# A change to a kernel

A Trainium2 kernel in Tile. Each change is traced through the code before it is run; then its result is given, and at the end why.

## The inputs

The reference program's inputs, by name, type and shape:

~~~text
x: float32 [1, 256, 512]
ctx_1024: float32 [1, 25088, 512]
L0_xattn_Wq: float32 [128, 512]
L0_xattn_bq: float32 [128]
L0_xattn_Wk: float32 [128, 512]
L0_xattn_bk: float32 [128]
L0_xattn_Wv: float32 [512, 512]
L0_xattn_bv: float32 [512]
L0_attn_w_q: float32 [1024, 512]
L0_attn_w_kv: float32 [128, 512]
L0_attn_w_out: float32 [512, 1024]
L0_attn_ln_g: float32 [512]
L0_attn_ln_b: float32 [512]
L0_attn_lno_g: float32 [512]
L0_attn_lno_b: float32 [512]
L0_ffn_gate_w: float32 [512, 64]
L0_ffn_shared_gate_w: float32 [512, 1]
L0_ffn_shared_gate_up_w: float32 [512, 2048]
L0_ffn_shared_down_w: float32 [1024, 512]
L0_ffn_expert_gate_up_w: float32 [64, 512, 512]
L0_ffn_expert_down_w: float32 [64, 256, 512]
~~~

## The kernel

This version passes the check below. Parts that the changes do not touch are left out, as marked.

~~~python
import math
from contextlib import ExitStack
import concourse.bass as bass
import concourse.tile as tile
from concourse import mybir
from concourse.masks import make_identity
from concourse._compat import with_exitstack
F32 = mybir.dt.float32
BF16 = mybir.dt.bfloat16
AF = mybir.ActivationFunctionType
ALU = mybir.AluOpType
AX = mybir.AxisListType
P = 128
EPS = 1e-5
# ... lines 15 to 17 left out
def tile_perceiver_layer(
    ctx: ExitStack,
# ... lines 20 to 22 left out
    wqT: bass.AP,
    bq: bass.AP,
    wkT: bass.AP,
    bk: bass.AP,
    wvT: bass.AP,
    bv: bass.AP,
    a_wqT: bass.AP,
    a_wkvT: bass.AP,
    a_woutT: bass.AP,
    ln_g: bass.AP,
    ln_b: bass.AP,
    lno_g: bass.AP,
    lno_b: bass.AP,
    gate_w: bass.AP,
    sgate_w: bass.AP,
    s_gate_up: bass.AP,
    s_down: bass.AP,
    e_gate_up: bass.AP,
    e_down: bass.AP,
    out: bass.AP,
):
    nc = tc.nc
    T, D = x.shape
    S = context.shape[0]
    QK = wqT.shape[1]
    INNER = a_wqT.shape[1]
    DH = a_wkvT.shape[1] // 2
    H = INNER // DH
    E = gate_w.shape[1]
    I = e_down.shape[1]
    IS = s_down.shape[0]
    NT = T // P
    ND = D // P
    NI = I // P
    J = 3
    HEAD = S % (J * P)
    G = 1 + S // (J * P)
    NE = INNER // P
    TOPK = 8
    assert HEAD == P
    const = ctx.enter_context(tc.tile_pool(name="const", bufs=1))
    act = ctx.enter_context(tc.tile_pool(name="act", bufs=1))
    work = ctx.enter_context(tc.tile_pool(name="work", bufs=2))
    small = ctx.enter_context(tc.tile_pool(name="small", bufs=4))
    cross = ExitStack()
    cpool = cross.enter_context(tc.tile_pool(name="cpool", bufs=2))
    psum = ctx.enter_context(tc.tile_pool(name="psum", bufs=1, space=bass.MemoryType.PSUM))
    pacc = cross.enter_context(tc.tile_pool(name="pacc", bufs=6, space=bass.MemoryType.PSUM))
    def keys_bank(name):
        return psum.tile([P, 512], F32, tag="keys", name=name)
    def scores_bank(name):
        return psum.tile([P, 512], F32, tag="scores", name=name)
    def sum_bank(name):
        return pacc.tile([P, 512], F32, tag="acc", name=name)
# ... lines 77 to 82 stand in the diff
        return t
    def rows(src):
        return src.rearrange("(c p) f -> p c f", p=P)
    NA = 4
    R = P // NA
    ctx_tiles = {}
    quarter_tiles = {}
    def blocks_of(g):
        return range(J) if g > 0 else (1,)
    def tokens_of(g):
        lo = HEAD + (g - 1) * J * P if g > 0 else 0
        return context[lo : lo + len(blocks_of(g)) * P, :]
    def load_quarters(g):
        q = cpool.tile([P, J * P // R, D // NA], F32, tag="quarters", name=f"quarters_{g}", bufs=3)
        for a in range(NA):
            nc.sync.dma_start(
                q[a * R : (a + 1) * R, :, :],
                tokens_of(g).rearrange("(b i) (a d) -> a i b d", i=R, a=NA)[a],
            )
        quarter_tiles[g] = q
    def load_context(g):
        t = cpool.tile([P, J, D], F32, tag="ctx", name=f"ctx_{g}", bufs=5)
        blocks = blocks_of(g)
        nc.sync.dma_start(
            t[:, blocks[0] : blocks[-1] + 1, :],
            tokens_of(g).rearrange("(j p) d -> p j d", p=P),
        )
# ... lines 110 to 131 stand in the diff
        def fetch(behind, parts=parts):
            for to, src in parts:
                first_ = to(t)[(slice(0, 1),) * len(shape)].rearrange(flat)
                nc.gpsimd.tensor_copy(first_, behind)
                nc.sync.dma_start(to(t), src)
        if halves:
            half = len(parts) // 2
            return t, [
                lambda behind, some=some: fetch(behind, some)
                for some in (parts[:half], parts[half:])
            ]
        return t, fetch
    def all_of(src):
        return (lambda t: t), src
    def by_chunks(src):
        return [
            ((lambda t, c=c: t[:, c : c + 1, :]), src[c * P : (c + 1) * P, :].unsqueeze(1)) for c in range(ND)
        ]
    wvT_sb, fetch_wv = later("wvT", [P, ND, D], *by_chunks(wvT))
    bv_sb, fetch_bv = later("bv", [P, D], all_of(bv[0].partition_broadcast(P)))
    a_wqT_sb, fetch_aq = later("a_wqT", [P, ND, INNER], *by_chunks(a_wqT), halves=True)
    a_wkv_sb, fetch_akv = later("a_wkv", [P, ND, 2 * DH], all_of(rows(a_wkvT)))
    a_wout_sb, fetch_aout = later(
        "a_wout",
        [P, NE, D],
        *(
            ((lambda t, i=i: t[:, i : i + NE // 2, :]), rows(a_woutT)[:, i : i + NE // 2, :])
            for i in (0, NE // 2)
        ),
        halves=True,
    )
    ln_g_sb, fetch_lng = later("ln_g", [P, ND], all_of(ln_g))
    ln_b_sb, fetch_lnb = later("ln_b", [P, ND], all_of(ln_b))
    lno_g_sb, fetch_lnog = later("lno_g", [P, D], all_of(lno_g.partition_broadcast(P)))
    lno_b_sb, fetch_lnob = later("lno_b", [P, D], all_of(lno_b.partition_broadcast(P)))
    gates_sb, fetch_gates = later(
        "gates",
        [P, ND, E + 1],
        ((lambda t: t[:, :, 0:E]), rows(gate_w)),
        ((lambda t: t[:, :, E : E + 1]), rows(sgate_w)),
    )
    in_group = {
        24: [fetch_wv],
        27: [fetch_aq[0]],
        30: [fetch_aq[1]],
        33: [fetch_bv, fetch_akv, fetch_lng, fetch_lnb],
        36: [fetch_aout[0]],
        39: [fetch_aout[1]],
        42: [fetch_lnog, fetch_lnob, fetch_gates],
    }
    def keep_warm(*widths):
        pi = keys_bank("pi")
        for n in widths:
            in_turn(
                nc.tensor.matmul(
                    pi[:, 0:n], lhsT=idle_sb[:, 0:P], rhs=idle_sb[:, 0:n], start=True, stop=True
                )
# ... lines 189 to 196 stand in the diff
    nc.gpsimd.iota(ramp_i, pattern=[[1, E]], base=0, channel_multiplier=0)
    ramp_sb = const.tile([1, E], F32, tag="ramp", name="ramp_sb")
    nc.gpsimd.tensor_copy(ramp_sb, ramp_i)
    number_i = const.tile([E, 1], mybir.dt.int32, tag="number_i", name="number_i")
    nc.gpsimd.iota(number_i, pattern=[[0, 1]], base=0, channel_multiplier=1)
    number_sb = const.tile([E, 1], F32, tag="number", name="number_sb")
    nc.gpsimd.tensor_copy(number_sb, number_i)
    onesrow_sb = const.tile([1, E], BF16, tag="onesrow", name="onesrow_sb")
    nc.vector.memset(onesrow_sb, 1.0)
    slot_i = const.tile([P, T], mybir.dt.int32, tag="slot_i", name="slot_i")
    nc.gpsimd.iota(slot_i, pattern=[[1, T]], base=0, channel_multiplier=0)
    slot_sb = const.tile([P, T], F32, tag="slot", name="slot_sb")
    nc.gpsimd.tensor_copy(slot_sb, slot_i)
    token_n = const.tile([P, NT], mybir.dt.int32, tag="token_n", name="token_n")
    nc.gpsimd.iota(token_n, pattern=[[P, NT]], base=0, channel_multiplier=1)
    tokens_sb = const.tile([P, NT], BF16, tag="tokens", name="tokens_sb")
    const.tile([P, 16], F32, tag="spacer", name="spacer")
    nc.gpsimd.tensor_copy(tokens_sb, token_n)
    tri = const.tile([P, 2, P], F32, tag="tri", name="tri")
    nc.gpsimd.memset(tri, 0.0)
    nc.gpsimd.affine_select(
        out=tri,
        in_=tri,
        pattern=[[0, 2], [-1, P]],
        compare_op=ALU.is_ge,
        fill=NEG,
        base=0,
        channel_multiplier=1,
    )
    eps2_sb = const.tile([P, 1], F32, tag="eps2", name="eps2_sb")
    nc.vector.memset(eps2_sb, EPS * EPS)
    def moments(src, nm, twice=False):
        st = small.tile([P, 6], F32, tag="st", name=f"st_{nm}")
        in_turn(nc.vector.bn_stats(st, src))
        mv = small.tile([P, 2], F32, tag="mv", name=f"mv_{nm}")
        in_turn(nc.vector.bn_aggr(mv, st))
        sd = small.tile([P, 1], F32, tag="sd", name=f"sd_{nm}")
        if twice:
            in_turn(nc.scalar.activation(sd, mv[:, 1:2], AF.Sqrt, bias=eps2_sb, scale=1.0 + EPS))
        else:
            in_turn(nc.scalar.activation(sd, mv[:, 1:2], AF.Sqrt, bias=eps_sb))
        rs = small.tile([P, 1], F32, tag="rs", name=f"rs_{nm}")
        return mv[:, 0:1], sd, rs
    def layernorm(dst, src, nm, twice=False, parts=1):
        mean, sd, rs = moments(src, nm, twice)
        in_turn(nc.vector.reciprocal(rs, sd))
        n = D // parts
        for lo in range(0, D, n):
            in_turn(
                nc.vector.tensor_scalar(
                    dst[:, lo : lo + n], src[:, lo : lo + n], mean, rs, ALU.subtract, ALU.mult
                )
            )
    def transposed_tile(dst, src, t, nm, by_act, g=None, b=None, two=False):
        pt = among_three(f"pt_{nm}_{t}")
        pts = (pt, apart(f"pt_{nm}_{t}_behind")) if two else (pt, pt)
        def turned_chunk(c):
            return pts[c // (ND // 2)][:, c * P : (c + 1) * P]
        for c in range(ND):
            in_turn(nc.tensor.transpose(turned_chunk(c), src[:, t, c * P : (c + 1) * P], ident))
        to = dst[:, :, t * P : (t + 1) * P]
        if g is None:
            for lo, hi, copy in (
                (0, by_act, nc.scalar.copy),
                (by_act, ND, nc.vector.tensor_copy),
            ):
                assert not two or lo * 2 in (0, ND) and hi * 2 in (ND, 2 * ND)
                if lo < hi:
                    whole_bank = pts[lo // (ND // 2)].rearrange("p (c q) -> p c q", c=ND)
                    in_turn(copy(to[:, lo:hi, :], whole_bank[:, lo:hi, :]))
            return
        for c in range(ND):
            if c in by_act:
                in_turn(
                    nc.scalar.activation(
                        to[:, c, :], turned_chunk(c), AF.Identity, bias=b[:, c : c + 1],
                        scale=g[:, c : c + 1],
                    )
                )
            else:
                in_turn(
                    nc.vector.tensor_scalar(
                        to[:, c, :], turned_chunk(c), g[:, c : c + 1], b[:, c : c + 1],
                        ALU.mult, ALU.add,
                    )
                )
    turned_tiles = {}
    def new_turned(g):
        turned_tiles[g] = cpool.tile([P, ND, J * P // R, R], F32, tag="cT", name=f"cT_{g}")
        return turned_tiles[g]
# ... lines 287 to 330 stand in the diff
        return kT
    def scores(g, kT, zT, blocks):
        pz = scores_bank(f"pz_{g}_{blocks[0]}")
        for i, k in enumerate(blocks):
            at = blocks_of(g).index(k) * P
            in_turn(
                nc.tensor.matmul(
                    pz[:, i * T : (i + 1) * T],
                    lhsT=kT[:, at : at + P],
                    rhs=qT,
                    start=True,
                    stop=True,
                )
            )
        in_turn(
            nc.scalar.activation(
                zT[:, blocks[0] : blocks[-1] + 1, :].rearrange("p j t -> p (j t)"),
                pz[:, 0 : len(blocks) * T],
                AF.Sigmoid,
                scale=1.0 / math.sqrt(QK),
            )
        )
    WIDTH = 172
    third_at = (0, 340, 170)
    S_SUMS = """
        s0 a02 + a12
        s1 s0 - a00
        s2 a01 + s0
        s3 a10 - s1
        s4 a11 + s2
        s5 a11 - s3
        s6 s4 - a10
        s7 a00 - a02
        s8 a01 + s5
        s9 a01 + a02
    """
    T_SUMS = """
        t0 b01 + b21
        t2 b00 + t0
        t7 b00 + b01
        t11 b02 - t0
        t12 b11 + t7
        t5 b12 - b22
        t10 t5 - b11
        t6 b11 - b02
        t8 t2 + t4
    """
    T_SUMS_BY_POOL = """
        t1 b10 + b12
        t3 t1 - b22
        t9 b02 + t1
        t4 b20 - t3
    """
    T_COPIES_BY_ACT = "t13 b22, t14 b00"
# ... lines 385 to 435 left out
    def open_products():
        for i, names in enumerate(PRODUCTS):
            held = sum_bank(f"xacc_{i}")
            banks_of_products.append(held)
            at = 0
            for text in names:
                nm = text.split()[0]
                width = (WIDTH if nm in WIDE else WIDTH - 2) + (nm in WITH_ONES)
                product[nm] = (i, slice(at, at + width))
                at += width
            assert at <= 512
    t_tiles = []
    for i in range(2):
        t = cpool.tile([P, NT_SUMS, WIDTH + 2], F32, tag=f"T{i}", name=f"T_{i}", bufs=1)
# ... lines 450 to 452 left out
    class Named:
# ... lines 454 to 457 left out
        def __getitem__(self, nm):
            kind, at = nm[0], nm[1:]
            if kind == "a":
                i, k = int(at[0]), int(at[1])
                return self.z[:, k, i * P : (i + 1) * P]
            if kind == "b":
                lo = third_at[int(at[1])]
                return ctx_tiles[self.g][:, int(at[0]), lo : lo + WIDTH]
            if kind == "s":
                return self.s[:, int(at), :]
            return self.t[:, 10 if nm == "t1" else int(at), :]
    NARROW_T = ("t9", "t13")
    def do_sums(engine, text, named):
        for line in text.strip().splitlines():
            to, x_, op, y_ = line.split()
            o_, a_, b_ = named[to], named[x_], named[y_]
            if to[0] == "t":
                n = WIDTH - 2 if to in NARROW_T else WIDTH
                o_, a_, b_ = o_[:, 0:n], a_[:, 0:n], b_[:, 0:n]
            f = engine.tensor_add if op == "+" else engine.tensor_sub
            in_turn(f(o_, a_, b_))
    def context_sums_aside(g, named):
        if g == 0:
            return
        do_sums(nc.gpsimd, T_SUMS_BY_POOL, named)
        for line in T_COPIES_BY_ACT.split(", "):
            to, x_ = line.split()
            n = WIDTH - 2 if to in NARROW_T else WIDTH
            in_turn(nc.scalar.copy(named[to][:, 0:n], named[x_][:, 0:n]))
    def context_sums(g, named):
        do_sums(nc.vector, FIRST_T_SUMS if g == 0 else T_SUMS, named)
    def query_sums(g, named):
        named.s = cpool.tile([P, NS_SUMS, P], F32, tag="S", name=f"S_{g}")
        do_sums(nc.vector, FIRST_S_SUMS if g == 0 else S_SUMS, named)
    opened = set()
    def values(named, lo=0, hi=15):
        g = named.g
        banks = PRODUCTS if g > 0 else FIRST_PRODUCTS
        made = [
            (i, text.split(), text is banks[i][-1])
            for i in (BANK_ORDER if g < G - 1 else LAST_ORDER)
            for text in banks[i]
        ]
        for i, (nm, lhs, rhs), last in made[lo:hi]:
            cols = product[nm][1]
            n = cols.stop - cols.start
            in_turn(
                nc.tensor.matmul(
                    banks_of_products[i][:, cols],
                    lhsT=named[lhs],
                    rhs=named[rhs][:, 0:n],
                    start=i not in opened,
                    stop=(g == G - 1 and last),
# ... lines 511 to 519 stand in the diff
            nc.vector.tensor_scalar(
# ... lines 521 to 556 stand in the diff
        if g + 3 < G:
            load_quarters(g + 3)
            load_context(g + 3)
        named.z = zT = cpool.tile([P, J, T], F32, tag="zT", name=f"zT_{g}", bufs=3)
        context_sums(g, named)
        blocks = blocks_of(g)
        early, middle = (2, 5) if g == 1 else (0, 4)
        if before is not None:
            values(before, 0, early)
        scores(g, kT, zT, blocks[0:2])
        if before is not None:
            values(before, early, middle)
        if len(blocks) > 2:
            scores(g, kT, zT, blocks[2:3])
        if g + 1 < G:
            kT = keys(g + 1)
        if before is not None:
            values(before, middle)
        query_sums(g, named)
        if BY_PE <= g + 2 < G:
            turn(g + 2)
        for fetch in in_group.get(g, ()):
            fetch(zT[0:1, 0, 0:1])
        before, named = named, Named(g + 1)
        if g + 1 < G:
            context_sums_aside(g + 1, named)
    values(before)
    zc = work.tile([P, NT, D], F32, tag="tok", name="zc")
    held = cpool.tile([P, J, 512], F32, tag="quarters", name="held", bufs=3)
    u = cpool.tile([P, NU_SUMS, WIDTH], F32, tag="u", name="u", bufs=1)
    widths = {}
    for n, (i, parts) in enumerate(HELD.items()):
        for first_, last_ in parts:
            cols = slice(product[first_][1].start, product[last_][1].stop)
            in_turn(nc.scalar.copy(held[:, n, cols], banks_of_products[i][:, cols]))
    def result(nm):
        if nm[0] == "p":
            i, cols = product[nm.rstrip("h")]
            widths[nm] = WIDTH if nm.rstrip("h") in WIDE else WIDTH - 2
            if nm[-1] == "h":
                return held[:, list(HELD).index(i), cols]
            return banks_of_products[i][:, cols]
        if nm[0] == "c":
            at = third_at[int(nm[2])]
            return zc[:, int(nm[1]), at : at + WIDTH]
        return u[:, int(nm[1:]), :]
    for line in RESULTS.strip().splitlines():
        to, x_, op, y_ = line.split()
        a_, b_, o_ = result(x_), result(y_), result(to)
        n = widths[to] = min(widths[x_], widths[y_])
        assert to not in ("c01", "c11") or n == WIDTH
        if to[0] == "c" and to[2] != "1":
            n = WIDTH - 2
        f = nc.vector.tensor_add if op == "+" else nc.vector.tensor_sub
        in_turn(f(o_[:, 0:n], a_[:, 0:n], b_[:, 0:n]))
    rsum = act.tile([P, NT], F32, tag="rsum", name="rsum")
    for t, text in enumerate(SCORE_SUMS):
# ... lines 614 to 619 left out
    zcT = work.tile([P, ND, T], F32, tag="tokT", name="zcT")
    def turn_zc(t, *where):
        for i, bank_of in enumerate(where):
            pt = bank_of(f"pt_zc_{t}_{i}")[:, 0 : 2 * P]
            for k in range(2):
                c = 2 * i + k
                in_turn(
                    nc.tensor.transpose(
                        pt[:, k * P : (k + 1) * P], zc[:, t, c * P : (c + 1) * P], ident
                    )
                )
            pc = pt.rearrange("p (c q) -> p c q", c=2)
            for lo, hi in ((0, 1), (1, 2)) if t == i == 0 else ((0, 2),):
                in_turn(
                    nc.scalar.copy(
                        zcT[:, 2 * i + lo : 2 * i + hi, t * P : (t + 1) * P], pc[:, lo:hi, :]
                    )
                )
    turn_zc(0, sum_bank, keys_bank)
    x1 = act.tile([P, NT, D], F32, tag="x1", name="x1")
    for t in range(NT):
        in_turn(
            nc.vector.scalar_tensor_tensor(
                x_sb[:, t, :], bv_sb, rsum[:, t : t + 1], x_sb[:, t, :], ALU.mult, ALU.add
            )
        )
    an = work.tile([P, NT, D], F32, tag="tok", name="an")
    anT = work.tile([P, ND, T], F32, tag="tokT", name="anT")
    pys = [scores_bank("py_0"), keys_bank("py_1")]
    def project_values(t, chunks, lo=0, hi=D):
# ... lines 650 to 660 left out
    turn_zc(1, sum_bank, sum_bank)
    project_values(0, range(2, ND))
    cross.close()
    late_psum = ctx.enter_context(
        tc.tile_pool(name="late_psum", bufs=1, space=bass.MemoryType.PSUM)
    )
    pairs = ctx.enter_context(tc.tile_pool(name="pairs", bufs=2, space=bass.MemoryType.PSUM))
# ... lines 668 to 683 left out
    project_values(1, range(ND), 0, D // 2)
    project_values(1, range(ND - 1), D // 2, D)
    for t in range(NT):
        if t == 1:
            transposed_tile(anT, an, 0, "an", (0, 1, 3), ln_g_sb, ln_b_sb, two=True)
            project_values(1, range(ND - 1, ND), D // 2, D)
        in_turn(nc.vector.tensor_add(x1[:, t, :], pys[t], x_sb[:, t, :]))
# ... lines 691 to 702 left out
    QUARTERS = {
        k: sum(n for part in ROUNDS for of, n in part if of == k)
        for k in sorted({of for part in ROUNDS for of, _ in part})
# ... lines 706 to 712 left out
    late = ctx.enter_context(tc.tile_pool(name="late", bufs=1))
    dram = ctx.enter_context(tc.tile_pool(name="dram", bufs=1, space=bass.MemoryType.DRAM))
    wpool = ctx.enter_context(tc.tile_pool(name="wpool", bufs=3))
    hidden = ctx.enter_context(tc.tile_pool(name="hidden", bufs=3))
    sums = ctx.enter_context(tc.tile_pool(name="sums", bufs=1))
    heads_end = ExitStack()
    work_b = heads_end.enter_context(tc.tile_pool(name="work_b", bufs=2))
    hpool = heads_end.enter_context(tc.tile_pool(name="hpool", bufs=1))
    def load_shared(k):
        gu = wpool.tile([P, ND, 2 * I], F32, tag="gu", name=f"gu_s{k}")
        dn = wpool.tile([P, NI, D], F32, tag="dn", name=f"dn_s{k}")
        k *= I
        nc.sync.dma_start(gu[:, :, 0:I], rows(s_gate_up)[:, :, k : k + I])
        nc.sync.dma_start(gu[:, :, I : 2 * I], rows(s_gate_up)[:, :, IS + k : IS + k + I])
        to_dn = dn, rows(s_down[k : k + I, :])
# ... lines 728 to 733 left out
    SP, ACT = (nc.sync, mybir.EngineType.SP), (nc.scalar, mybir.EngineType.Activation)
    weights_of_tokens = dram.tile([E + 1, T], F32, tag="weights_of_tokens", name="weights_of_tokens")
    scale_rooms = [
        w.rearrange("p c e -> p (c e)")[:, lo : lo + T]
        for w in (wqT_sb, wkT_sb)
        for lo in range(0, ND * QK, T)
# ... lines 740 to 742 left out
    def load_expert(k, by=SP):
        queue, engine = by
        mark = in_turn if by is SP else lambda ins: ins
        gu = wpool.tile([P, ND, 2 * I], F32, tag="gu", name=f"gu_{k}")
        dn = wpool.tile([P, NI, D], F32, tag="dn", name=f"dn_{k}")
# ... lines 748 to 755 left out
        mark(
            queue.dma_start(
# ... lines 758 to 761 left out
        mark(
            queue.dma_start(dn, e_down[bass.ds(e, 1)].rearrange("o (c p) f -> p (o c) f", p=P))
        )
        if ("e", k) in SEVEN + LAST:
            sc = scales["e", k] = scale_rooms[1 + k % 3]
            mark(queue.dma_start(*spread(sc, bass.ds(e, 1))))
# ... lines 768 to 774 left out
    def weights_block(n, half, k):
        gu, _ = weights[n]
        return gu[:, k * HALVES : (k + 1) * HALVES, half * I : (half + 1) * I]
    def sums_of_weights(n, *which):
        made = halves_of_sums.setdefault(n, {})
        for i in which:
            if i == 3:
                made[i] = weights_block(n, 1, 0)
            else:
                made[i] = sums.tile(
                    [P, HALVES, I], F32, tag="s_gu", name=f"s{i}_gu_{n[0]}{n[1]}", bufs=5
# ... lines 786 to 810 left out
    HALF = D // 2
# ... lines 812 to 819 left out
    def right_sums_for_seven(n, engine=nc.gpsimd):
        _, dn = weights[n]
        t_ = work.tile([P, 4, HALF], F32, tag="tokT", name=f"t_{n[0]}{n[1]}")
# ... lines 823 to 832 left out
    def queries(e, lo=0, hi=T, where=apart, chunks=range(ND), copied=True):
        if chunks[0] == 0:
            begun[e, lo] = where(f"pa_{e}_{lo}")
# ... lines 836 to 846 left out
        if chunks[-1] == ND - 1 and copied:
            queries_copied(e, lo, hi, by_act=e == 0)
    def queries_copied(e, lo=0, hi=T, by_act=True):
        to, src = aq[:, e, lo:hi], begun.pop((e, lo))[:, 0 : hi - lo]
        if by_act:
            in_turn(nc.scalar.activation(to, src, AF.Copy, scale=1.0 / DH))
        else:
            in_turn(nc.vector.tensor_scalar(to, src, 1.0 / DH, None, ALU.mult))
    vT = hpool.tile([P, T], F32, tag="vT", name="vT")
    def keys_and_values(lo, hi):
# ... lines 857 to 867 left out
        in_turn(nc.scalar.copy(kk[0:DH, lo:hi], pkk[0:DH, 0 : hi - lo]))
        in_turn(nc.vector.tensor_copy(kk[DH:P, lo:hi], pkk[0:DH, 0 : hi - lo]))
        in_turn(nc.vector.tensor_copy(vT[DH:P, lo:hi], pkk[DH:P, 0 : hi - lo]))
    def turn_values():
        pv = among_three("pv")
        for t in range(NT):
            in_turn(
                nc.tensor.transpose(
                    pv[:, t * DH : (t + 1) * DH], vT[DH:P, t * P : (t + 1) * P], ident[DH:P, DH:P]
# ... lines 877 to 881 left out
    queries(1, 0, P, where=among_three)
    transposed_tile(anT, an, 1, "an", (0, 1), ln_g_sb, ln_b_sb, two=True)
    warm = small.tile([P, 1], F32, tag="warm", name="warm", bufs=1)
    in_turn(nc.scalar.activation(warm, eps_sb, AF.Exp))
    queries(2, 0, P, where=lambda name: banks(name)[:, 0, :])
    keys_and_values(P, T)
    queries(0, P, T)
    x2 = late.tile([P, NT, D], F32, tag="x2", name="x2")
    xb = hpool.tile([P, NT, D], F32, tag="xb", name="xb")
# ... lines 891 to 906 left out
    def fill(n):
        for _ in range(n):
            project(*fillers.pop(0))
    def scored(e):
        ps = banks(f"ps_{e}")
        parts = []
        for t in range(NT):
            nk = (t + 1) * P
            lo = t * P
            parts.append(ps[:, :, lo : lo + nk])
            for i in range(2):
                half = slice(i * DH, (i + 1) * DH)
                in_turn(
                    nc.tensor.matmul(
                        ps[:, i, lo : lo + nk],
                        lhsT=aq[half, e, t * P : (t + 1) * P],
                        rhs=kk[half, 0:nk],
# ... lines 924 to 927 left out
        scores_of[e] = parts, [], []
    def masked(e):
        parts, maxima, _ = scores_of[e]
        for t, sc in enumerate(parts):
            diagonal = sc[:, :, t * P : (t + 1) * P]
            in_turn(nc.vector.tensor_add(diagonal, diagonal, tri))
        for t, sc in enumerate(parts):
            nmx = small.tile([P, 2], F32, tag="nmx", name=f"nmx_{e}_{t}")
            in_turn(nc.vector.tensor_reduce(nmx, sc, AX.X, ALU.max, negate=True))
            maxima.append(nmx)
    def exponential(e, t):
        parts, maxima, found = scores_of[e]
        nm = f"{e}_{t}"
        pe = work_b.tile([P, 2, (t + 1) * P], F32, tag=f"pe{t}", name=f"pe_{nm}", bufs=3)
        sums = small.tile([P, 2, 1], F32, tag="sums", name=f"sums_{nm}")
        for i in range(2):
            in_turn(
                nc.scalar.activation(
                    pe[:, i, :], parts[t][:, i, :], AF.Exp, bias=maxima[t][:, i : i + 1],
# ... lines 947 to 950 left out
    def divided(e, t):
        pe, sums = scores_of[e][2][t]
        rs = small.tile([P, 2, 1], F32, tag="rsm", name=f"rsm_{e}_{t}")
# ... lines 954 to 961 left out
    def turned(e, where, by_act):
        found = [pe for pe, _ in scores_of.pop(e)[2]]
        done = []
        pts = [where[kt](f"ptp_{e}_{kt}") for kt in range(NT)]
        for t, i, kt in ((0, 0, 0), (0, 1, 0), (1, 0, 0), (1, 0, 1), (1, 1, 0), (1, 1, 1)):
            o = i * (NT - kt) * P + (t - kt) * P
            in_turn(
                nc.tensor.transpose(
                    pts[kt][:, o : o + P], found[t][:, i, kt * P : (kt + 1) * P], ident
                )
            )
        for kt, pt in enumerate(pts):
            n = (NT - kt) * P
            pT = work_b.tile([P, 2, n], F32, tag=f"pT{kt}", name=f"pT_{e}_{kt}")
            to = pT.rearrange("p i q -> p (i q)")
            if kt in by_act:
                in_turn(nc.scalar.copy(to, pt[:, : 2 * n]))
            else:
                in_turn(nc.vector.tensor_copy(to, pt[:, : 2 * n]))
            done.append(pT)
        return done
    def weighted(e, done, *where):
        if len(where) == NT:
            for t in range(NT):
                po = where[t](f"po_{e}_{t}")
# ... lines 987 to 997 left out
                in_turn(nc.scalar.copy(oT[:, e, t * P : (t + 1) * P], po[:, 0:P]))
            return
        po = where[0](f"po_{e}")
        for kt, pT in enumerate(done):
# ... lines 1002 to 1012 left out
    def output_copied(e):
        in_turn(nc.scalar.copy(oT[:, e, :], outputs.pop(e)[:, :T]))
    outputs = {}
    scores_of = {}
    queries(1, P, T, where=among_three)
    turn_values()
    half = ND // 2
    queries_of = (
        ([(2, P, T, keys_bank), (3, 0, T, apart)], [(4, 0, T, third_bank)]),
        ([(5, 0, T, apart)], [(6, 0, T, keys_bank, range(half))]),
        ([(6, 0, T, keys_bank, range(half, ND))], [(7, 0, T, apart)]),
# ... lines 1024 to 1040 left out
        before = (2 * d - 2, 2 * d - 1) if d else ()
        free = apart if d == 2 else keys_bank
# ... lines 1043 to 1085 left out
    fn = work.tile([P, NT, D], F32, tag="tok", name="fn")
    fT = late.tile([P, ND, T], F32, tag="fT", name="fT")
    rows_of_tokens = dram.tile([T, D], F32, tag="rows_of_tokens", name="rows_of_tokens")
    def attended(t):
        mean, sd, rs = moments(pw[t], f"o{t}")
        on = work_b.tile([P, D], F32, tag="on", name=f"on_{t}")
# ... lines 1092 to 1097 left out
        in_turn(
            nc.vector.scalar_tensor_tensor(
                x2[:, t, :], on, rs, xb[:, t, :], ALU.mult, ALU.add
            )
        )
        layernorm(fn[:, t, :], x2[:, t, :], f"f{t}", parts=t + 1)
# ... lines 1104 to 1116 left out
    few = ctx.enter_context(tc.tile_pool(name="few", bufs=1))
# ... lines 1118 to 1121 left out
    def route(t):
# ... lines 1123 to 1133 left out
        lg = small.tile([P, E + 1], F32, tag="lg", name=f"lg_{t}")
        if t == 0:
            in_turn(nc.scalar.copy(lg, pl[:, : E + 1]))
# ... lines 1137 to 1139 left out
    def choose(t):
        lg = pls[t]
        top = small.tile([P, TOPK], F32, tag="top", name=f"top_{t}")
        nc.vector.max(top, lg[:, 0:E])
        rest = small.tile([P, E], F32, tag="rest", name=f"rest_{t}")
# ... lines 1145 to 1147 left out
        ntop = small.tile([P, 1], F32, tag="ntop", name=f"ntop_{t}")
        nc.vector.tensor_scalar(ntop, top[:, 0:1], -1.0, None, ALU.mult)
        ex = small.tile([P, E], F32, tag="ex", name=f"ex_{t}")
        in_turn(nc.scalar.activation(ex, lg[:, 0:E], AF.Exp, bias=ntop))
        nc.vector.tensor_mul(ex, ex, chosen)
        es = small.tile([P, 1], F32, tag="es", name=f"es_{t}")
        nc.vector.tensor_reduce(es, ex, AX.X, ALU.add)
        rs = small.tile([P, 1], F32, tag="res", name=f"res_{t}")
# ... lines 1156 to 1158 left out
    def turn_weights():
        pt = bank("pt_wt")
        for t in range(NT):
            nc.tensor.transpose(pt[0 : E + 1, t * P : (t + 1) * P], wt[:, t, :], ident)
        nc.vector.tensor_copy(wT, pt[0 : E + 1, :T])
        nc.gpsimd.dma_start(weights_of_tokens, wT)
        nc.gpsimd.dma_start(*spread(scale_rooms[0], slice(E, E + 1)))
# ... lines 1166 to 1168 left out
    BOTH = [(half, f) for half in range(2) for f in range(NI)]
    AHEAD = BOTH[:1]
    def gate_up_products(n, halves, lo, hi, mark=lambda ins: ins, parts=BOTH, chunks=range(ND)):
        gu, _ = weights[n]
        for half, f in parts:
            ph = halves[half]
            col = half * I + f * P
# ... lines 1176 to 1185 left out
    def gate_up(n, following=None):
# ... lines 1187 to 1193 left out
        elif n == ("s", 1):
            halves = second
            turn_weights()
            gate_up_products(n, halves, P, T, parts=AHEAD)
            gate_up_products(n, halves, 0, T, parts=BOTH[len(AHEAD) :])
        else:
            halves = [bank(f"ph_{nm}_{half}") for half in range(2)]
# ... lines 1201 to 1221 left out
        for to, x_, y_ in (
            (t1, tokens_block(0, 1), tokens_block(0, 0)),
            (t2, tokens_block(1, 1), t1),
            (t3, tokens_block(1, 1), tokens_block(0, 1)),
            (t4, t2, tokens_block(1, 0)),
        ):
            in_turn(nc.vector.tensor_sub(to, x_, y_))
    def gate_up_by_seven(n, following):
# ... lines 1230 to 1243 left out
        def product(i, lhs, rhs):
            if i % 2 == 0:
                banks_of.append(bank(f"ph_{nm}_{i // 2}"))
# ... lines 1247 to 1271 left out
        in_turn(nc.scalar.copy(m1, p1))
# ... lines 1273 to 1335 left out
    def sums_for_seven(n, hT):
        _, dn = weights[n]
        s_ = hidden.tile([P, 4, P], F32, tag="s", name=f"s_{n[0]}{n[1]}", bufs=2)
# ... lines 1339 to 1349 left out
    def down_by_seven(n, hT):
        _, dn = weights.pop(n)
# ... lines 1352 to 1368 left out
    def add_seven():
        u = work.tile([P, 4, HALF], F32, tag="tokT", name="u_seven")
        p5 = u[:, 0, :]
        nc.scalar.copy(p5, product_of_seven("p5"))
# ... lines 1373 to 1382 left out
    first, second = (
        [pair[:, half, :] for half in range(2)]
# ... lines 1385 to 1398 left out
    WIDE_PARTS = [(t, 0, D) for t in range(NT)]
    LAST_PARTS = WIDE_PARTS[:-1] + [(NT - 1, lo, lo + D // 2) for lo in range(0, D, D // 2)]
    def down(n, hT, parts=WIDE_PARTS):
# ... lines 1402 to 1404 left out
        _, dn = weights.pop(n)
        if n in LAST:
# ... lines 1407 to 1409 left out
            for t, lo, hi in LAST_PARTS:
                pd = bank(f"pd_last_{t}_{lo}")[:, 0 : hi - lo]
# ... lines 1412 to 1426 left out
        for t, lo, hi in parts:
            pd = bank(f"pd_{nm}_{t}_{lo}")[:, 0 : hi - lo]
# ... lines 1429 to 1437 left out
            nc.vector.scalar_tensor_tensor(
                y[:, t, lo:hi], pd, w, y[:, t, lo:hi], ALU.mult, ALU.add
            )
    def run(names, next_, between, last=WIDE_PARTS):
        pending = []
        for i, n in enumerate(names):
# ... lines 1444 to 1459 left out
    def counted():
        pc = bank("pc")
        for t in range(NT):
            nc.tensor.matmul(
                pc[0:1, :E],
# ... lines 1465 to 1470 left out
        nc.vector.scalar_tensor_tensor(key, pc[0:1, :E], float(E), ramp_sb, ALU.mult, ALU.add)
# ... lines 1472 to 1481 left out
        nc.vector.tensor_reduce(nact, wanted, AX.X, ALU.add)
# ... lines 1483 to 1503 left out
    def load_first():
        parts = [load_expert(k) for k in range(3)]
        for what in (0, (9,), (10,), put_off, 1, 0, (11,), 2, (12,), 1, (13,), 2):
# ... lines 1507 to 1510 left out
            else:
                next(parts[what])
# ... lines 1513 to 1537 left out
    few_rows = few.tile([P, NR, D], F32, tag="few_rows", name="few_rows")
    few_turned_rows = {}
    places_of = few.tile([P, NT, NR, P], BF16, tag="of", name="places_of", bufs=2)
    few_hidden = {}
    rows_of_slots = [
        dram.tile([len(rs) * P, D], F32, tag=f"rows_of_slots_{i}", name=f"rows_of_slots_{i}")
        for i, rs in enumerate(STORED)
# ... lines 1545 to 1553 left out
    few_dn = {
        k: [a_wout_sb[:, i * NI + f, :] for f in range(NI)] for i, k in enumerate((11, 12, 13, 14))
# ... lines 1556 to 1558 left out
    def load_few(k):
        queue, engine = SP
        gu = few_gu.get(k)
        if gu is None:
            gu = few.tile([P, ND, 2 * I], F32, tag="gu", name=f"gu_{k}", bufs=3)
        dn = few_dn.get(k)
        if dn is None:
            dn = few.tile([P, NI, D], F32, tag="dn", name=f"dn_{k}", bufs=2)
# ... lines 1567 to 1574 left out
        in_turn(
            queue.dma_start(
# ... lines 1577 to 1579 left out
        for f, to in enumerate(dn):
            in_turn(
                queue.dma_start(
# ... lines 1583 to 1594 left out
    for r in range(NR):
        for k, within, n, ahead in slots_of_round(r):
            at = r * P + within - ahead
            assert place_of.setdefault(k, at) == at
            if ahead:
                continue
            if places and QUARTERS[k] == 1:
                k0, many, at0 = places[-1]
                if QUARTERS[k0] == 1 and (k, at) == (k0 + many, at0 + many * QUARTER):
                    places[-1] = (k0, many + 1, at0)
                    continue
            places.append((k, 1, at))
    numbers = few.tile([P, 3, FEW], F32, tag="numbers", name="numbers")
    for k, n in QUARTERS.items():
        row_0 = min(rs[0] for rs in STORED if place_of[k] // P in rs) * P
        for i, value in enumerate((n * QUARTER, n * QUARTER - 1, place_of[k] - row_0)):
# ... lines 1611 to 1616 left out
    def ranked_tokens():
# ... lines 1618 to 1634 left out
        nc.vector.scalar_tensor_tensor(
# ... lines 1636 to 1639 left out
            ALU.add,
# ... lines 1641 to 1643 left out
    def seated():
        flat = places_of.rearrange("p t r s -> p t (r s)")
        for t in range(NT):
            for k, many, at in places:
                n = QUARTERS[k] * QUARTER
                i = k - WHOLE
                if many == 1:
                    nc.vector.tensor_scalar(
                        flat[:, t, at : at + n],
# ... lines 1653 to 1657 left out
                else:
                    nc.vector.tensor_tensor(
                        flat[:, t, at : at + many * n].rearrange("p (e s) -> p e s", e=many),
                        slot_sb[:, 0:n].unsqueeze(1).to_broadcast([P, many, n]),
                        rank[:, t, i : i + many].unsqueeze(2).to_broadcast([P, many, n]),
# ... lines 1663 to 1704 left out
    def gathered(r):
        pt = bank(f"pt_slots_{r}")
        for c in range(ND):
            in_turn(
                nc.tensor.transpose(
                    pt[:, c * P : (c + 1) * P], few_rows[:, r, c * P : (c + 1) * P], ident
                )
            )
        fTf = few.tile([P, ND, P], F32, tag="fTf", name=f"fTf_{r}", bufs=2)
        in_turn(nc.scalar.copy(fTf.rearrange("p c s -> p (c s)"), pt))
        few_turned_rows[r] = fTf
    def quarters(r):
        if len(ROUNDS[r]) == 1:
            return [(ROUNDS[r][0][0], slice(0, P))]
        return [
            (k, slice(q, q + QUARTER))
            for k, first, n, _ in slots_of_round(r)
            for q in range(first, first + n, QUARTER)
        ]
    def few_gate_up(r):
# ... lines 1725 to 1737 left out
        hf = few.tile([P, I], F32, tag="hf", name=f"hf_{r}", bufs=2)
# ... lines 1739 to 1741 left out
    def few_turned(r):
        hf = few_hidden.pop(r)
        pt = bank(f"pt_few_{r}")
        for f in range(NI):
            in_turn(
                nc.tensor.transpose(pt[:, f * P : (f + 1) * P], hf[:, f * P : (f + 1) * P], ident)
            )
        hTf = few.tile([P, NI, P], F32, tag="hTf", name=f"hTf_{r}", bufs=2)
        nc.scalar.copy(hTf.rearrange("p f s -> p (f s)"), pt[:, : NI * P])
        few_hidden[r] = hTf
    def few_down(r):
# ... lines 1753 to 1765 left out
        of_sb = few.tile([P, D], F32, tag="of", name=f"of_{r}", bufs=2)
        nc.scalar.copy(of_sb, po)
        stored, part = next((i, rs) for i, rs in enumerate(STORED) if r in rs)
        at = part.index(r) * P
        nc.gpsimd.dma_start(rows_of_slots[stored][at : at + P, :], of_sb)
    BETWEEN_LOADS = ((0, 14), (2, 8), (2, 7))
    rooms_of_tokens = {}
    def few_fetched(*experts):
        if not rooms_of_rows:
            for j in range(2):
                more = work.tile([P, NT, D], F32, tag="tok", name=f"more_rows_{j}")
                rooms_of_rows.extend(more[:, i, :] for i in range(NT))
            rooms_of_rows.extend(few_rows[:, i, :] for i in range(NR))
        for t in range(NT):
            for k in experts:
# ... lines 1781 to 1784 left out
                last = max(r for r, part in enumerate(ROUNDS) for of, _ in part if of == k)
                stored, part = next((i, rs) for i, rs in enumerate(STORED) if last in rs)
# ... lines 1787 to 1793 left out
    def few_added(*experts):
        for t in range(NT):
            for k in experts:
                i = k - WHOLE
                in_turn(
                    nc.vector.scalar_tensor_tensor(
# ... lines 1800 to 1804 left out
                        ALU.add,
                    )
                )
    def places(lo, hi, also=(), by=SP, last=WIDE_PARTS):
        between = {}
        for i in range(hi - lo - 3):
            load = load_expert(lo + 3 + i, by)
            between.setdefault(i, []).append(lambda load=load: next(load))
# ... lines 1813 to 1815 left out
            between[i].append(lambda load=load: next(load))
        for i, f in also:
            between.setdefault(i, []).append(f)
        for k in range(lo, min(lo + 3, hi)):
            if ("e", k) not in weights:
                for _ in load_expert(k, by):
# ... lines 1822 to 1828 left out
    def store(queue, parts):
        for t, lo, hi in parts:
            queue.dma_start(out[t * P : (t + 1) * P, lo:hi], y[:, t, lo:hi])
    def remaining():
        lo, kept = WHOLE, E - WHOLE - GROUP
# ... lines 1834 to 1897 left out
def kernel(**inputs):
# ... lines 1899 to 1906 left out
    laid = {
        "x": whole("x")[0],
        "context": whole("ctx_1024")[0],
        "wqT": turned("L0_xattn_Wq"),
        "bq": whole("L0_xattn_bq")[:, None],
        "wkT": turned("L0_xattn_Wk"),
        "bk": whole("L0_xattn_bk")[:, None],
# ... lines 1914 to 1945 left out
~~~

## The check

Each version is built for the chip and then run in the instruction-level simulator with its race detector on. The run must end, and the outputs must be finite and agree with the reference within bounds. A version can fail by a data race, a semaphore race, a deadlock, NaN or inf, wrong values, a read of memory that it has not written, or a refusal by the build. The simulator fills memory that was never written with NaN and refuses most reads of bytes that still belong to an earlier tile. Tile gives a tile its slot at its first write; tiles of one tag take their slots in the order in which the code first writes them, while other ready work may be reordered; a deadlock over slots is found when the kernel is built.

## Change 1, to the kernel above

~~~diff
--- before.py
+++ after.py
@@ -77,6 +77,8 @@
     in_turn = tc.keep_in_program_order
     idle_sb = cpool.tile([P, J, D], F32, tag="ctx", name="idle_sb", bufs=5)[:, 0, :]
     in_turn(nc.vector.memset(idle_sb, 0.0))
+    eps_sb = const.tile([P, 1], F32, tag="eps", name="eps_sb")
+    in_turn(nc.vector.memset(eps_sb, EPS))
     def load(name, shape, src, pool=const, queue=nc.sync):
         t = pool.tile(shape, F32, tag=name, name=name, bufs=1)
         queue.dma_start(t, src)
@@ -110,22 +112,28 @@
         ctx_tiles[g] = t
     BY_PE = 2
     x_sb = act.tile([P, NT, D], F32, tag="x", name="x_sb")
-    for t, queue in enumerate((nc.sync, nc.scalar)):
-        queue.dma_start(x_sb[:, t, :], x[t * P : (t + 1) * P, :])
+    for t in range(NT):
+        in_turn(nc.sync.dma_start(x_sb[:, t, :], x[t * P : (t + 1) * P, :]))
     load_context(0)
-    wqT_sb = load("wqT", [P, ND, QK], rows(wqT), queue=nc.scalar)
-    wk_plain_sb = load("wk_plain", [P, ND, QK], rows(wkT), cpool)
+    ctx_tiles[1] = cpool.tile([P, J, D], F32, tag="ctx", name="ctx_1", bufs=5)
+    for k in blocks_of(1):
+        in_turn(nc.sync.dma_start(ctx_tiles[1][:, k, :], tokens_of(1)[k * P : (k + 1) * P, :]))
+    load_quarters(2)
+    load_context(2)
+    warm_sd = small.tile([P, 1], F32, tag="warm_sd", name="warm_sd", bufs=1)
+    in_turn(nc.scalar.activation(warm_sd, eps_sb, AF.Sqrt))
+    wkT_sb = const.tile([P, ND, QK], F32, tag="wkT", name="wkT_sb")
+    for a in range(NA):
+        in_turn(
+            nc.scalar.dma_start(
+                wkT_sb[a * R : (a + 1) * R, :, :],
+                wkT.rearrange("(a c r) e -> a r c e", a=NA, r=R)[a],
+            )
+        )
+    wqT_sb = const.tile([P, ND, QK], F32, tag="wqT", name="wqT_sb")
+    in_turn(nc.scalar.dma_start(wqT_sb, rows(wqT)))
     bk_sb = load("bk", [QK, 1], bk, queue=nc.gpsimd)
     bq_sb = load("bq", [QK, 1], bq, queue=nc.gpsimd)
-    load_context(1)
-    load_quarters(2)
-    wkT_sb = const.tile([P, ND, QK], F32, tag="wkT", name="wkT_sb")
-    for a in range(NA):
-        nc.sync.dma_start(
-            wkT_sb[a * R : (a + 1) * R, :, :],
-            wkT.rearrange("(a c r) e -> a r c e", a=NA, r=R)[a],
-        )
-    load_context(2)
     def later(name, shape, *parts, halves=False):
         t = const.tile(shape, F32, tag=name, name=name)
         flat = ("p f -> p f", "p a f -> p (a f)", "p a b f -> p (a b f)")[len(shape) - 2]
@@ -189,8 +197,6 @@
             )
     ident = const.tile([P, P], F32, tag="ident", name="ident")
     make_identity(nc, ident)
-    eps_sb = const.tile([P, 1], F32, tag="eps", name="eps_sb")
-    nc.vector.memset(eps_sb, EPS)
     ones_sb = const.tile([P, 1], BF16, tag="ones", name="ones_sb")
     nc.vector.memset(ones_sb, 1.0)
     ramp_i = const.tile([1, E], mybir.dt.int32, tag="ramp_i", name="ramp_i")
@@ -287,44 +293,34 @@
     def turn(g):
         q = quarter_tiles.pop(g)
         in_turn(nc.vector.transpose(new_turned(g), q.rearrange("p b (c r) -> p c b r", r=R)))
-    def turn_by_pe(g):
+    def turn_by_pe(g, copies):
         cT = new_turned(g)
         blocks = blocks_of(g)
-        n = len(blocks)
-        many = 512 // (n * P)
-        for lo in range(0, ND, many):
-            pt = sum_bank(f"ptc_{g}_{lo}")[:, 0 : many * n * P]
-            for c in range(lo, lo + many):
-                for i, k in enumerate(blocks):
-                    at = ((c - lo) * n + i) * P
-                    in_turn(
-                        nc.tensor.transpose(
-                            pt[:, at : at + P],
-                            ctx_tiles[g][:, k, c * P : (c + 1) * P],
-                            ident,
-                        )
-                    )
-            to = cT[:, lo : lo + many, 0 : n * P // R, :]
-            src = pt.rearrange("p (c b r) -> p c b r", c=many, r=R)
-            if lo % 2:
-                in_turn(nc.vector.tensor_copy(to, src))
-            else:
-                in_turn(nc.scalar.copy(to, src))
+        for i, k in enumerate(blocks):
+            pt = sum_bank(f"ptc_{g}_{k}")
+            parts = ctx_tiles[g][:, k, :].rearrange("p (a c r) -> p c a r", a=NA, r=R)
+            for c in range(ND):
+                in_turn(nc.tensor.transpose(pt[:, c * P : (c + 1) * P], parts[:, c], ident))
+            src = pt.rearrange("p (c b r) -> p c b r", c=ND, r=R)
+            for lo, hi, copy in copies[i]:
+                to = cT[:, lo:hi, i * P // R : (i + 1) * P // R, :]
+                in_turn(copy(to, src[:, lo:hi]))
     def keys(g):
         cT = turned_tiles.pop(g)
         n = len(blocks_of(g)) * P
-        w = wkT_sb if g >= BY_PE else wk_plain_sb
         pk = keys_bank(f"pk_{g}")[:, 0:n]
         for c in range(ND):
             in_turn(
                 nc.tensor.matmul(
                     pk,
-                    lhsT=w[:, c, :],
+                    lhsT=wkT_sb[:, c, :],
                     rhs=cT[:, c, 0 : n // R, :].rearrange("p b r -> p (b r)"),
                     start=(c == 0),
                     stop=(c == ND - 1),
                 )
             )
+            if g == 0 and c == ND // 2 - 1:
+                turn_xn(1)
         kT = cpool.tile([QK, J * P], F32, tag="kT", name=f"kT_{g}")
         for lo, hi in ((0, P), (P, n)) if 0 < g < 3 else ((0, n),):
             in_turn(nc.scalar.activation(kT[:, lo:hi], pk[:, lo:hi], AF.Identity, bias=bk_sb))
@@ -511,9 +507,25 @@
                 )
             )
             opened.add(i)
-    keep_warm(D, D, 3 * P)
+    keep_warm(D, D)
+    by_act, by_vector = nc.scalar.copy, nc.vector.tensor_copy
     xn = work.tile([P, NT, D], F32, tag="tok", name="xn")
+    xnT = work.tile([P, ND, T], F32, tag="tokT", name="xnT")
+    def turn_xn(t):
+        pt = sum_bank(f"pt_xn_{t}")
+        for c in range(ND):
+            in_turn(
+                nc.tensor.transpose(
+                    pt[:, c * P : (c + 1) * P], xn[:, t, c * P : (c + 1) * P], ident
+                )
+            )
+        pc = pt.rearrange("p (c q) -> p c q", c=ND)
+        for lo, hi, copy in (
+            ((0, ND, by_act),) if t == 0 else ((0, ND // 2, by_vector), (ND // 2, ND, by_act))
+        ):
+            in_turn(copy(xnT[:, lo:hi, t * P : (t + 1) * P], pc[:, lo:hi]))
     found = [moments(x_sb[:, t, :], f"x{t}") for t in range(NT)]
+    turn_by_pe(0, [((0, ND, by_act),)])
     for t, (mean, sd, rs) in enumerate(found):
         in_turn(nc.vector.reciprocal(rs, sd))
         in_turn(
@@ -521,36 +533,34 @@
                 xn[:, t, :], x_sb[:, t, :], mean, rs, ALU.subtract, ALU.mult
             )
         )
-    turn_by_pe(0)
-    xnT = work.tile([P, ND, T], F32, tag="tokT", name="xnT")
-    pxs = [sum_bank(f"pt_xn_{c}") for c in range(0, ND, 2)]
-    for t in range(NT):
-        for c in range(ND):
-            at = (c % 2) * T + t * P
-            in_turn(
-                nc.tensor.transpose(
-                    pxs[c // 2][:, at : at + P], xn[:, t, c * P : (c + 1) * P], ident
-                )
-            )
-    for i, copy in enumerate((nc.vector.tensor_copy, nc.scalar.copy)):
-        in_turn(copy(xnT[:, 2 * i : 2 * i + 2, :].rearrange("p c t -> p (c t)"), pxs[i]))
+    turn_xn(0)
+    kT = keys(0)
     warm = small.tile([P, 1], F32, tag="warm", name="warm_0", bufs=1)
     in_turn(nc.scalar.activation(warm, eps_sb, AF.Sigmoid))
-    kT = keys(0)
     pq = sum_bank("pq")
-    for c in range(ND):
-        in_turn(
-            nc.tensor.matmul(
-                pq[:, :T],
-                lhsT=wqT_sb[:, c, :],
-                rhs=xnT[:, c, :],
-                start=(c == 0),
-                stop=(c == ND - 1),
-            )
-        )
     qT = cpool.tile([QK, T], F32, tag="qT", name="qT", bufs=1)
-    in_turn(nc.vector.tensor_scalar(qT, pq[:, :T], bq_sb, None, ALU.add))
-    turn_by_pe(1)
+    for t in range(NT):
+        tokens_ = slice(t * P, (t + 1) * P)
+        for c in range(ND):
+            in_turn(
+                nc.tensor.matmul(
+                    pq[:, tokens_],
+                    lhsT=wqT_sb[:, c, :],
+                    rhs=xnT[:, c, tokens_],
+                    start=(c == 0),
+                    stop=(c == ND - 1),
+                )
+            )
+        in_turn(nc.vector.tensor_scalar(qT[:, tokens_], pq[:, tokens_], bq_sb, None, ALU.add))
+    half = ND // 2
+    turn_by_pe(
+        1,
+        [
+            ((0, ND, by_act),),
+            ((0, ND, by_vector),),
+            ((0, half, by_act), (half, ND, by_vector)),
+        ],
+    )
     open_products()
     before, named = None, Named(0)
     for g in range(G):
~~~

### Trace

1. The hunks, in diff order.
   - `eps_sb` and its memset move up beside `idle_sb`, with `in_turn` (pool `const`).
   - Loads: both `x_sb` halves go on `nc.sync`. `ctx_1` is loaded as three block DMAs, and quarters 2 and context 2 load earlier. `warm_sd` is a new [P,1] tile in `small`. `wkT_sb` and `wqT_sb` load from `nc.scalar`, and `wk_plain_sb` is gone.
   - The old `eps_sb` lines are removed.
   - `turn_by_pe(g, copies)` uses one `acc` bank per block, with permuted chunks. `keys` always uses `wkT_sb`, and calls `turn_xn(1)` inside group 0.
   - `keep_warm` loses one width. `turn_xn` is added, using one `acc` bank per token block, and `turn_by_pe(0)` moves ahead of the normalisation.
   - `pq` and `qT` are made in two token halves, and `turn_by_pe(1, ...)` gets three copy lists.

2. Sizes. `pt.rearrange("p (c q) -> p c q", c=ND)` on a 512-column bank with q = P gives ND = 4, and D = 512. NA = 4, so R = 32. `xnT` copies and `slice(t * P, ...)` need T = NT * P. `pq[:, :T]` and `2 * P` per `turn_zc` bank are consistent with NT = 2, T = 256.

3. Does the permuted weight match the permuted transpose for groups 0 and 1? `wkT.rearrange("(a c r) e -> a r c e", a=NA, r=R)[a]` puts row d = 128a + 32c + r at partition 32a + r, chunk c. In the new code `rearrange("p (a c r) -> p c a r", a=NA, r=R)` followed by `parts[:, c]` lists columns d = 128a + 32c + r in order (a, r). Transposed, that column lands on partition 32a + r. For c = 0, partition 33 holds d = 129 on both sides. For c = 3, partition 127 holds d = 384 + 96 + 31 = 511 on both sides. The contraction pairs equal features, so dropping `wk_plain_sb` leaves the keys unchanged.

4. Does the copy land where `keys` reads? The PSUM column is c*128 + 32b + r for token p = 32b + r. `src` is [P, 4, 4, 32] and the destination is `cT[:, lo:hi, i * P // R : (i + 1) * P // R, :]`.
   - Group 0: `blocks_of(0)` is (1,), i = 0, so b goes to 0:4. `keys(0)` reads `0 : n // R` = 0:4. The source is `ctx_tiles[0][:, 1, :]`, which `load_context(0)` wrote at `blocks[0]` = 1.
   - Group 1: i = 0, 1, 2 fill 0:4, 4:8, 8:12, and `keys(1)` reads 0:12.
   - The copy lists cover c = 0:4, 0:4, and 0:2 with 2:4. Every byte read is written.

5. Is `parts[:, c]`, shaped [128, 4, 32], a legal transpose input? Dim 0 steps one partition row. The later dims step 128 and 1 elements, inside the 512-element row. The Trainium skill says that an engine operand takes its partitions from dim 0 and every later dim is an element step, up to a 4-D layout. It is fp32 in SBUF and has 128 columns in total, against a [128, 128] output. Whether the builder wants two written dims here is not printed, so nothing shown refuses it. This remains a residual uncertainty.

6. `ctx_1`: `tokens_of(1)` starts at HEAD = 128 and spans 384 rows. For k = 0, 1, 2 the rows 0:128, 128:256, 256:384 go to `[:, k, :]`. The former `"(j p) d -> p j d"` gives the same placement. First writes under tag `ctx` are idle, ctx_0, ctx_1, ctx_2, then ctx_3 in the loop at g = 0: five slots, five tiles. ctx_4 takes a slot freed by `idle_sb` once the warm-up matmuls end, as far as printed lines show. Quarters 2 comes before 3, with three slots.

7. `acc` slots, six of them. First writes run ptc_0_1, pt_xn_0, pt_xn_1, pq, ptc_1_0, ptc_1_1, ptc_1_2, then the products. The seventh needs ptc_0_1's slot, whose only readers are ACT copies issued before `keys(0)`. Product banks are first written in `values(before)`, from g = 1 on, after all these copies. Can a wait close a circle? PE order is ctx_0 transposes, xn block 0, keys chunks 0 and 1, xn block 1, keys chunks 2 and 3, pq, ctx_1. ACT order is the two Sqrts, ptc_0 copy, pt_xn_0 copy, half of pt_xn_1, kT, Sigmoid, then copies. DVE order is statistics, the xn normalisation, half of pt_xn_1, qT halves, copies. Each wait points to an earlier item in this list, so no cycle forms.

8. `turn_xn(1)` sits between chunk 1 and chunk 2 of the open `pk` group. Does it disturb the group? `pk` lives in the `keys` bank and pt_xn_1 in an `acc` bank. The Trainium skill confines a `first_mm` clear to the bank of the output, so chunk 2 still accumulates. `xn[:, 1, :]` is written by the DVE loop before `turn_xn(0)` and `keys(0)` are traced.

9. `pq` halves share a bank. With t = 0, four matmuls finish 0:128, then DVE reads them into `qT`. With t = 1, `start=True` clears the bits of the whole bank. The first group has stopped, and the Trainium skill says only bits are cleared, not data. Could DVE read while PE writes? Same-bank accesses by two engines in one tile are serialised by Tile's bank tracking, so the t = 1 matmul waits for the read. The t = 1 result overwrites 128:256 and accumulates from there. Both halves of `qT` are written before `scores` reads them.

10. ACT and DVE both read pt_xn_1 and ptc_1_2, on one bank. The same tracking orders those reads, so no collision arises. Destination halves 0:2 and 2:4 are disjoint.

11. Early names. `eps_sb` is written before `warm_sd` reads it, and before `moments`. `warm_sd` is written and never read, which is harmless. `ident` is made by `make_identity` before `turn_by_pe(0)` runs. `turn_xn` and `xnT` are bound before `keys(0)` is called. `by_act` is a parameter wherever printed functions use it, so the outer name does not leak. `half = ND // 2` is bound again later with the same value. `wqT_sb` and `wkT_sb` keep tags and shapes, so `scale_rooms` is unaffected.

12. Space: `wk_plain` is freed from `cpool` and a few bytes are added in `small`, so growth is nil. The cT tag, with two slots, sees cT_0, cT_1, then cT_2 after `keys(0)` has released cT_0.

13. Forecast. No fault follows from the printed lines. The riskiest access is the permuted three-dim transpose input. The line `"p (a c r) -> p c a r"` closes its values against `"(a c r) e -> a r c e"`, leaving only an unseen builder check. The split `pq` bank is closed by same-bank ordering. A pass is expected.

Verdict before the run: it passes the check (chance of passing: 84 in 100).

### Result

The version was refused by the build.

~~~text
AssertionError: matmul: the stationary operand (lhsT) lowers to [[1536, 128], [128, 4], [1, 32]], which must be a [K, M] pattern with exactly one free dimension (got 3 dims including the partition dim); slice or rearrange lhsT so its free dims merge (the compiler back end: "RHS AP can only have one free dimension")
  line 1953, in kernel: tile_perceiver_layer(tc, *args)
  line 528, in tile_perceiver_layer: turn_by_pe(0, [((0, ND, by_act),)])
  line 303, in turn_by_pe: in_turn(nc.tensor.transpose(pt[:, c * P : (c + 1) * P], parts[:, c], ident))
~~~

## Trying a fix

The message rejects the stationary operand of `nc.tensor.transpose`: `[[1536, 128], [128, 4], [1, 32]]`. The 1536 is the row of `ctx`, J * D = 3 * 512; 128 and 32 come from the view `"p (a c r) -> p c a r"`, whose `parts[:, c]` takes 32 columns every 128. These two free dims cannot merge, and the data of a transpose is stationary. Step 5 weighed only the 4-D operand layout. The permutation must stay, because `keys` now uses only `wkT_sb`. A repair must therefore supply each permuted chunk as 128 consecutive columns. Copying a block into a small tile does so, without bringing back the second weight load `wk_plain`. The other stationary operands in the diff, `xn`, `wkT_sb` and `wqT_sb`, already have one free dim.

~~~diff
--- before.py
+++ after.py
@@ -300,6 +300,10 @@
             pt = sum_bank(f"ptc_{g}_{k}")
             parts = ctx_tiles[g][:, k, :].rearrange("p (a c r) -> p c a r", a=NA, r=R)
+            straight = cpool.tile([P, ND, P], F32, tag="straight", name=f"straight_{g}_{k}", bufs=1)
+            in_turn(
+                nc.gpsimd.tensor_copy(straight.rearrange("p c (a r) -> p c a r", r=R), parts)
+            )
             for c in range(ND):
-                in_turn(nc.tensor.transpose(pt[:, c * P : (c + 1) * P], parts[:, c], ident))
+                in_turn(nc.tensor.transpose(pt[:, c * P : (c + 1) * P], straight[:, c, :], ident))
             src = pt.rearrange("p (c b r) -> p c b r", c=ND, r=R)
             for lo, hi, copy in copies[i]:
~~~

Each `straight[:, c, :]` has one free dim of 128 columns in the order (a, r), so the transposes meet the build's rule and still match `wkT_sb`. The tile takes 2 KiB per partition in `cpool`, as much as `wk_plain` did. With one slot, each copy waits for the previous block's transposes, which precede it in the code, so no circle forms. The main risk is a later fault of the reordered start that this refusal hid. Chance of passing: 82 in 100.

The patched version passed the check.

The run confirms that `straight` closes the refusal; the patched version was not run on a chip. The fault is cured by one Pool copy for each block in place of direct transposes from `ctx_tiles`; with `bufs=1` that copy cannot overlap the previous block's transposes. "Step 5 weighed only" is false: it also left the builder's wish for two dims open. "must therefore supply" overstates: columns at one constant step would satisfy the rule too. The first copy waits for no earlier block.

## Why change 1 failed

The deciding rule, one free dimension for the stationary operand, comes from the message. These two free dims would merge only where the outer step equals the inner step times the inner count, which would be 32 here. Before the change, `ctx_tiles[g][:, k, c * P : (c + 1) * P]` was a contiguous slice, and `wk_plain_sb` kept the weights of these groups in the same order.

On a chip. The build refuses this version, so no program exists and nothing reaches a chip.

The trace in hindsight. Step 5 went wrong. It wrote down the steps 128 and 1, then concluded that "nothing shown refuses it", resting on the skill's general statement that an engine operand may have up to a 4-D layout. It did not ask whether the two free dims merge into one. It left the builder's wish for two dims open, and step 13 named this the riskiest access, yet forecast a pass.

The printed code gave a warning: the removed lines sliced contiguous columns. Testing whether 128 equals 32 * 1 would have shown that these dims cannot merge. The rule itself is known here from the message.

Step 3's feature matching is right, and the patched version keeps that order, but it settles values, not legality. Step 7 counts two Sqrts on the Scalar engine; there are three, `warm_sd` and one for each of two `moments` calls. That does not affect its argument. Step 11 says that `by_act` is a parameter wherever printed functions use it; `turn_xn` has no such parameter and reads the outer name, which is bound before the first call, so nothing breaks.

To carry over. When a change feeds `nc.tensor.transpose` or an lhsT a rearranged view instead of a contiguous slice, write out its [step, count] pairs and check that the free dims merge into one (outer step equals inner step times inner count).
